# Filler matmuls on TensorE around the prologue's maxima-row step, and an early Silu activation on ScalarE at the end of the last attention stage

A Trainium2 kernel in raw Bass, reviewed for correctness before it was run.

## The reference

~~~python
import numpy as np
import jax
import jax.numpy as jnp
def _softmax(x, axis=-1):
    return jax.nn.softmax(x, axis=axis)
def _gelu(x):
    return jax.nn.gelu(x, approximate=True)
def _silu(x):
    return jax.nn.silu(x)
def _sigmoid(x):
    return jax.nn.sigmoid(x)
def _layernorm(x, axis=-1, eps=1e-05):
    m = jnp.mean(x, axis=axis, keepdims=True)
    v = jnp.var(x, axis=axis, keepdims=True)
    return (x - m) / jnp.sqrt(v + eps)
def _scatter_add(tgt, idx, src, axis=0):
    return tgt.at[idx].add(src)
def _segment_sum(src, seg, n):
    return jax.ops.segment_sum(src, seg, n)
kernel_name = 'mk_seq_postln_d1_jaxref_r8_3904c6'
def setup_inputs(seed: int=0):
    np.random.seed(seed)
    _w = jnp.asarray
    def _L0_attn_setup():
        import jax, jax.numpy as jnp
        import numpy as np
        D_MODEL, N_HEADS, BATCH, SEQ = (128, 16, 2, 256)
        def get_freqs(seq, n_dim):
            inv_freq = 1.0 / 10000.0 ** (jnp.arange(0, n_dim, 2, dtype=jnp.float32) / n_dim)
            pos = jnp.arange(seq, dtype=jnp.float32)
            return pos[:, None] * inv_freq[None, :]
        def rope(x, freq):
            cos = jnp.cos(freq)[None, :, None, :]
            sin = jnp.sin(freq)[None, :, None, :]
            x1, x2 = (x[..., ::2], x[..., 1::2])
            r1 = x1 * cos - x2 * sin
            r2 = x1 * sin + x2 * cos
            return jnp.stack([r1, r2], axis=-1).reshape(x.shape)
        key = jax.random.key(seed)
        ks = jax.random.split(key, 5)
        w_scale = 0.01
        return {'x': jax.random.normal(ks[0], (BATCH, SEQ, D_MODEL), dtype=jnp.float32), 'qw': jax.random.normal(ks[1], (D_MODEL, D_MODEL), dtype=jnp.float32) * w_scale, 'kw': jax.random.normal(ks[2], (D_MODEL, D_MODEL), dtype=jnp.float32) * w_scale, 'vw': jax.random.normal(ks[3], (D_MODEL, D_MODEL), dtype=jnp.float32) * w_scale, 'ow': jax.random.normal(ks[4], (D_MODEL, D_MODEL), dtype=jnp.float32) * w_scale}
    _L0_attn_in = _L0_attn_setup()
    def _L0_ffn_setup():
        import jax, jax.numpy as jnp
        import numpy as np
        B, S, D, F, E, K = (4, 256, 128, 512, 4, 2)
        key = jax.random.key(seed)
        k = jax.random.split(key, 6)
        x = jax.random.normal(k[0], (B, S, D), jnp.float32)
        router_w = jax.random.normal(k[1], (D, E), jnp.float32) * D ** (-0.5)
        router_b = jnp.zeros((E,), jnp.float32)
        w1 = jax.random.normal(k[2], (E, D, F), jnp.float32) * 0.02
        w3 = jax.random.normal(k[3], (E, D, F), jnp.float32) * 0.02
        w2 = jax.random.normal(k[4], (E, F, D), jnp.float32) * 0.02
        return {'x': x, 'router_w': router_w, 'router_b': router_b, 'w1': w1, 'w3': w3, 'w2': w2}
    _L0_ffn_in = _L0_ffn_setup()
    _d = {'L0_attn_x': _L0_attn_in['x'], 'L0_attn_qw': _L0_attn_in['qw'], 'L0_attn_kw': _L0_attn_in['kw'], 'L0_attn_vw': _L0_attn_in['vw'], 'L0_attn_ow': _L0_attn_in['ow'], 'L0_ffn_router_w': _L0_ffn_in['router_w'], 'L0_ffn_router_b': _L0_ffn_in['router_b'], 'L0_ffn_w1': _L0_ffn_in['w1'], 'L0_ffn_w3': _L0_ffn_in['w3'], 'L0_ffn_w2': _L0_ffn_in['w2']}
    _x0 = _d['L0_attn_x']
    _d['L0_attn_x'] = jax.random.normal(jax.random.fold_in(jax.random.key(seed), 1), (2, 1024, 128), dtype=_x0.dtype)
    del _x0
    return _d
def reference(L0_attn_x, L0_attn_qw, L0_attn_kw, L0_attn_vw, L0_attn_ow, L0_ffn_router_w, L0_ffn_router_b, L0_ffn_w1, L0_ffn_w3, L0_ffn_w2):
    def _L0_attn_ref(x, qw, kw, vw, ow):
        import jax, jax.numpy as jnp
        import numpy as np
        D_MODEL, N_HEADS, BATCH, SEQ = (128, 16, 2, 256)
        def get_freqs(seq, n_dim):
            inv_freq = 1.0 / 10000.0 ** (jnp.arange(0, n_dim, 2, dtype=jnp.float32) / n_dim)
            pos = jnp.arange(seq, dtype=jnp.float32)
            return pos[:, None] * inv_freq[None, :]
        def rope(x, freq):
            cos = jnp.cos(freq)[None, :, None, :]
            sin = jnp.sin(freq)[None, :, None, :]
            x1, x2 = (x[..., ::2], x[..., 1::2])
            r1 = x1 * cos - x2 * sin
            r2 = x1 * sin + x2 * cos
            return jnp.stack([r1, r2], axis=-1).reshape(x.shape)
        batch, seq, dim = x.shape
        n_heads = N_HEADS
        n_dim = dim // n_heads
        Q = (x @ qw).astype(jnp.float32).reshape(batch, seq, n_heads, n_dim)
        K = (x @ kw).astype(jnp.float32).reshape(batch, seq, n_heads, n_dim)
        V = (x @ vw).astype(jnp.float32).reshape(batch, seq, n_heads, n_dim)
        freq = get_freqs(seq, n_dim)
        Q = rope(Q, freq)
        K = rope(K, freq)
        Q = jnp.transpose(Q, (0, 2, 1, 3))
        K = jnp.transpose(K, (0, 2, 1, 3))
        V = jnp.transpose(V, (0, 2, 1, 3))
        scale = jnp.sqrt(jnp.float32(n_dim))
        score = jnp.einsum('bhqd,bhkd->bhqk', Q, K) / scale
        causal = jnp.tril(jnp.ones((1, 1, seq, seq), dtype=jnp.float32))
        score = score - 10000000000.0 * (1.0 - causal)
        score = score - jnp.max(score, axis=-1, keepdims=True)
        weights = jax.nn.softmax(score, axis=-1)
        attn = jnp.einsum('bhqk,bhkd->bhqd', weights, V)
        merged = jnp.transpose(attn, (0, 2, 1, 3)).reshape(batch, seq, dim)
        return (merged @ ow).astype(x.dtype)
    def _L0_ffn_ref(x, router_w, router_b, w1, w3, w2):
        import jax, jax.numpy as jnp
        import numpy as np
        B, S, D, F, E, K = (4, 256, 128, 512, 4, 2)
        b, s, d = x.shape
        T = b * s
        e = router_w.shape[1]
        xf = x.reshape(T, d)
        logits = xf @ router_w + router_b
        probs = jax.nn.softmax(logits, axis=-1)
        top_p, top_i = jax.lax.top_k(probs, K)
        top_p = top_p / jnp.sum(top_p, axis=-1, keepdims=True)
        gates = jnp.zeros((T, e), xf.dtype).at[jnp.arange(T)[:, None], top_i].add(top_p)
        h = jax.nn.silu(jnp.einsum('td,edf->etf', xf, w1)) * jnp.einsum('td,edf->etf', xf, w3)
        expert_out = jnp.einsum('etf,efd->etd', h, w2)
        out = jnp.einsum('te,etd->td', gates, expert_out)
        return out.reshape(b, s, d)
    x = L0_attn_x
    x = _layernorm(x + _L0_attn_ref(x, L0_attn_qw, L0_attn_kw, L0_attn_vw, L0_attn_ow), axis=-1)
    x = _layernorm(x + _L0_ffn_ref(x, L0_ffn_router_w, L0_ffn_router_b, L0_ffn_w1, L0_ffn_w3, L0_ffn_w2), axis=-1)
    return x
_drawn_inputs = setup_inputs
def setup_inputs(seed=0):
    import zlib
    import numpy as np
    out = dict(_drawn_inputs(seed))
    spreads = {'L0_ffn_router_b': (0.0, 0.8)}
    factors = {'L0_attn_qw': 8.0,
     'L0_attn_kw': 8.0,
     'L0_attn_vw': 8.0,
     'L0_attn_ow': 8.0,
     'L0_ffn_router_w': 8.0,
     'L0_ffn_w1': 6.408,
     'L0_ffn_w3': 6.392,
     'L0_ffn_w2': 6.372}
    for name, (base, spread) in spreads.items():
        noise = np.random.default_rng([zlib.crc32(name.encode()), seed]).standard_normal(out[name].shape)
        drawn = base * np.exp(spread * noise) if base else spread * noise
        out[name] = jnp.asarray(drawn.astype(out[name].dtype))
    for name, factor in factors.items():
        out[name] = (out[name] * factor).astype(out[name].dtype)
    return out
~~~

## The kernel before

This version passed the check below.

Parts that the change does not touch are left out, as marked.

~~~python
from contextlib import ExitStack
import numpy as np
import concourse.bass as bass
from concourse import mybir
F32 = mybir.dt.float32
F32R = mybir.dt.float32r
BF16 = mybir.dt.bfloat16
ALU = mybir.AluOpType
ACT = mybir.ActivationFunctionType
AX = mybir.AxisListType
P = 128
B, S, D = 2, 1024, 128
H = 16
DH = D // H
E, F = 4, 512
T = B * S
EPS = 1e-5
GH = 4
QD = P // GH
NG = H // GH
GROUPS = B * NG
CH = 512
NC = S // CH
CHUNKS = T // CH
TI = CH // P
NPR = 2
HR = P // NPR
QB = P // NPR
NB = CH // QB
KT = S // P
PARTS = 3
PRODUCTS = 6
Q_AT = ((2, 5, 1), (1, 6, 4), (0, 1, 1))
K_AT = ((0, 3, 1), (3, 6, 2), (4, 5, 1))
KROWS = PRODUCTS * DH
QROWS = KROWS + PARTS
MASKED = -1e30
LOWEST = -3e38
FT = F // P
UNITS = E * FT
def s_width(j, half):
    return min(CH, QB * (j + 1) - half * CH)
S_UNITS = [(j // NB, prs, j, half) for j in range(S // QB) for half in range(j // NB + 1)
           for prs in (((0, 1),) if NPR * s_width(j, half) <= CH else ((0,), (1,)))]
def t_off(c, kt):
    return P * max(0, kt - TI * c)
def t_heads(c, kt):
    return 2 if CH - t_off(c, kt) > CH // 2 else GH
T_TILES = [(c, kt) for c in range(NC) for kt in range(TI * (c + 1))]
T_UNITS = [(c, kt, h) for c, kt in T_TILES for h in range(GH // t_heads(c, kt))]
T_END = [sum(u[:2] in T_TILES[:t + 1] for u in T_UNITS) for t in range(len(T_TILES))]
NS = len(S_UNITS)
NT = len(T_UNITS)
SEG_S = [sum(u[0] == c for u in S_UNITS) for c in range(NC)]
SEG_T = [sum(u[0] == c for u in T_UNITS) for c in range(NC)]
NPV = len(T_TILES)
SB = 3
TB = 2
HB = 4
PB = 4
C_STEPS = 16
C_AT = [2 + 16 * r // 14 for r in range(C_STEPS)]
PROJ_FIRST = 4
PROJ_AT = (5, 9)
V_AT = 3
T_AT, PV_AT = (25, 27, 28, 30, 31, 33), (31, 33, 35, 37)
LATE_STEPS = 7
LATE_AT = [(0, at) for at in (2, 4, 6, 8, 14, 16, 18, 20, 22, 24, 29, 32, 36)] \
    + [(1, at) for at in (2, 4, 6, 8, 10, 12, 14, 16, 18, 21, 24, 27, 30, 33, 36)]
assert len(LATE_AT) == LATE_STEPS * 4
S_LATE, S_EARLY = 0, 2
MROWS_AT, MROWS0_AT = 2, 9
PV_LAG, PV_LAG_LAST = 2, 3
E_LAST = 3
WARM = (CH - QB, CH - QB, P)
RES_FROM = 2
def stage_plan(with_s, with_t):
    s_units = S_UNITS if with_s else []
    t_units = [(u, 0) for u in T_UNITS[T_END[0]:]] if with_t else []
    def s_work(units):
        return sum(60 + len(prs) * s_width(j, half) for _, prs, j, half in units)
    def t_work(units):
        return sum(60 + t_heads(c, kt) * (CH - t_off(c, kt)) for (c, kt, _), _ in units)
    plan = []
    done_s = 0
    if not with_t:
        for unit in s_units:
            if done_s in PROJ_AT:
                plan.append(("P", PROJ_FIRST + 2 + PROJ_AT.index(done_s)))
            if done_s == V_AT:
                plan.append(("V", CHUNKS - 1))
            if done_s in T_AT:
                plan.append(("T", *T_UNITS[T_AT.index(done_s)], 1))
            if done_s in PV_AT:
                plan.append(("PV", 0, PV_AT.index(done_s), 1))
            plan.append(("S", *unit))
            done_s += 1
            if done_s == SEG_S[0] + 3:
                plan.append(("MROWS", 0))
        return [(*step, 0) if step[0] == "MROWS" else step for step in plan + [("OCOPY", 0, 1), ("END",)]]
    lag = PV_LAG_LAST
    def pv(t):
        c, kt = T_TILES[t]
        return [("PV", c, kt, 0)] + ([("OCOPY", c, 0)] if kt == TI * (c + 1) - 1 else [])
    for x, ((c, kt, h), ahead) in enumerate(t_units):
        at = T_UNITS.index((c, kt, h)) + NT * ahead
        plan.append(("T", c, kt, h, ahead))
        if not with_s and at in C_AT:
            plan.append(("C", C_AT.index(at)))
        part = min(1, t_work(t_units[S_LATE:x + 1]) / max(1, t_work(t_units[S_LATE:len(t_units) - S_EARLY])))
        while done_s < len(s_units) and s_work(s_units[:done_s + 1]) <= part * s_work(s_units):
            plan.append(("S", *s_units[done_s]))
            done_s += 1
        if with_t and at - lag + 1 in T_END:
            plan += pv(T_END.index(at - lag + 1))
        if with_t and at == MROWS_AT:
            plan.append(("MROWS", NC - 1))
        if with_s and with_t and at == MROWS0_AT:
            plan.append(("MROWS", 0))
    assert done_s == len(s_units)
    if not with_s:
# ... lines 122 to 126 left out
    uses = iter(range(len(plan)))
    return [(*step, next(uses)) if step[0] == "MROWS" else step for step in plan]
STEADY_ORDER = "sstsmtssspsttssspssttssppssttsspmssttsspssttsspssttssspssttsspssttsspsttpp"
FIRST_ORDER = "ssssmsssssssststsstsstsssttsspssttsspmsttssspssttsspssttsspssttppp"
def steady_plan(order, done=0):
    s_units, small = iter(S_UNITS), iter([("MROWS", NC - 1), ("MROWS", 0)])
    t_units = iter([(*u, 0) for u in T_UNITS[T_END[done]:]] + [(*u, 1) for u in T_UNITS[:T_END[0]]])
    tiles, use, plan = iter(T_TILES[done + 1 if done else 0:]), iter(range(len(order))), []
# ... lines 135 to 147 left out
PROLOGUE = stage_plan(True, False)
STEADY = steady_plan(STEADY_ORDER)
assert [sum(x[0] == k for x in STEADY) for k in ("S", "T", "PV", "MROWS")] == [NS, NT, NPV, 2]
FIRST = steady_plan(FIRST_ORDER, done=TI - 1)
LAST = stage_plan(False, True)
STAGES = [PROLOGUE, FIRST] + [STEADY] * (GROUPS - 2) + [LAST]
JOBS = [(s, step) for s, plan in enumerate(STAGES) for step in plan if step[0] in ("S", "MROWS")]
JOB = {x: i for i, x in enumerate(JOBS)}
NJOBS = len(JOBS)
LAST_JOBS = sum(s < GROUPS for s, _ in JOBS)
def last_score(s, c):
    return JOB[s, ("S", *S_UNITS[sum(SEG_S[:c + 1]) - 1])]
PIECE = 3 * E * F // (GROUPS - 2)
assert NPV % PB == 0
W2_LAG = 3
EO_STEP = FT - 1 + W2_LAG
TR_STEP = EO_STEP + UNITS - FT + 3
STAT_STEP = TR_STEP
VAR_STEP = STAT_STEP + 2
RSTD_STEP = VAR_STEP + 1
Z_STEP = RSTD_STEP + 1
RDEN_STEP = 9
HEAD = Z_STEP + 1 - UNITS
PE_NEXT = {1: 3, 6: 10, 8: 13, 14: 18}
DVE_NEXT = {0: 1, 1: 3, 2: 4, 3: 5, 5: 8, 7: 11, 9: 13, 10: 14, 11: 15, 13: 17, 14: 18}
ACT_NEXT = {7: 11, 8: 12, 12: 16}
POOL_NEXT = {3: 6}
def next_steps(n, i, table):
    at = i * UNITS + n
    return [(ch, r) for ch in range(1, CHUNKS) for r, step in table.items() if (ch - 1) * UNITS + step == at]
assert C_STEPS <= UNITS and STAT_STEP < EO_STEP + 1 + UNITS
def transformer_block(nc, x_tok, x_feat, qw, kw, vw, ow, router_w, router_b, w_all,
                      cos_t, sin_t, ident_d, mask_d, tri_d, out):
    nc.disable_value_cache = True
    ctx = ExitStack()
    with ctx:
        def sb(name, shape, dt=F32):
            return ctx.enter_context(nc.sbuf_tensor(name, shape, dt))
        def sem(name):
            return ctx.enter_context(nc.semaphore(name))
        def ps(name, *banks):
            return ctx.enter_context(nc.psum_tensor(name, [P, *banks, CH], F32))
        low = [ps(f"bank{i}") for i in range(2)]
        t_bank = [ps(f"t_bank{i}", 2) for i in range(TB)]
        o_bank, small_bank = ps("o_bank"), ps("small_bank")
        bank = [*low, *(t[:, i, :] for t in t_bank for i in range(2)), o_bank, small_bank]
        job_bank = [low[0], low[1], small_bank]
        def halves(ch, e):
# ... lines 196 to 199 left out
        q_dram = nc.dram_tensor("q_scratch", (B * H * DH, PRODUCTS, S), BF16).ap()
        k_dram = nc.dram_tensor("k_scratch", (B * H * DH, PRODUCTS, S), BF16).ap()
        z_dram = nc.dram_tensor("zeros", (PARTS, S), BF16).ap()
        g_dram = nc.dram_tensor("gate_scratch", (CHUNKS, E, CH), F32).ap()
        den_dram = nc.dram_tensor("den_scratch", (B, H, S), F32).ap()
        rden_dram = nc.dram_tensor("rden_scratch", (B, H, S), F32).ap()
        turns_sb = sb("turns_sb", [P, 2, S])
        cos_sb, sin_sb = turns_sb[:, 0, :], turns_sb[:, 1, :]
        ident, ident_b = sb("ident", [P, P]), sb("ident_b", [P, P], BF16)
        tri = sb("tri", [P, 2, E * E])
        wqk = sb("wqk", [P, 4, D])
        wv, wo = sb("wv", [P, D]), sb("wo", [P, D])
        rw, rb = sb("rw", [P, E]), sb("rb", [P, E])
        xT = sb("xT", [P, T])
        x_res = sb("x_res", [P, T // P, D])
        w_raw = sb("w_raw", [P, PIECE])
# ... lines 216 to 219 left out
        q_flat = [sb(f"q_op{u}", [P, NPR * S], F32R) for u in range(2)]
        q_op = [flat[:, :].bitcast(BF16).rearrange("p (c k i q) -> p c k i q", c=NC, i=2, q=QB) for flat in q_flat]
        k_flat = [sb(f"k_op{u}", [P, NPR * S // 2], F32R) for u in range(2)]
        k_op = [flat[:, :].bitcast(BF16).rearrange("p (r t) -> p r t", r=NPR) for flat in k_flat]
        v_op = [sb(f"v_op{u}", [P, KT, GH, QD]) for u in range(2)]
        num = sb("num", [P, PB, GH, CH])
        early = num[:, 0:PB - 1, :, :].rearrange("p i h t -> p (i h t)").bitcast(BF16)\
            .rearrange("p (n r t) -> p n r t", n=2 * CHUNKS, r=PARTS)
        x_slots = x_res[:, :, :].rearrange("p i d -> p (i d)").rearrange("p (n t) -> p n t", t=CH)
        late_turn = [(x_slots[:, 0, :], x_slots[:, 1, :]), (x_slots[:, 2, :], x_slots[:, 3, :]),
                     (by_cos[:, 0, :], by_sin[:, 0, :]), (by_cos[:, 1, :], by_sin[:, 1, :])]
        late_third = roped[:, :, :].rearrange("p n t -> p (n t)").bitcast(BF16).rearrange("p (n t) -> p n t", t=CH)
        def rope_part(n, r):
            if n < 2 * NC:
                return early[:, n, r, :]
            if r == PARTS - 1:
                return late_third[:, n - PROJ_FIRST, :]
            return late_turn[n - PROJ_FIRST][1].bitcast(BF16)[:, r * CH:(r + 1) * CH]
        maxima = sb("maxima", [P, 2, NPR, S // QB])
        neg_max, rest = sb("neg_max", [P, NPR, NB]), sb("rest", [P, NPR, NB])
        max_part = [sb(f"max_part{c}", [P, PARTS, NPR, NB], BF16) for c in range(NC)]
        max_rows = [sb(f"max_rows{c}", [NPR * PARTS * NB, P], BF16) for c in range(NC)]
        o_sb = [sb(f"o_sb{i}", [P, S]) for i in range(2)]
        o_all, rden_all, den_sb = xT, sb("rden_all", [P, T]), sb("den_sb", [P, B, P])
        v_tok = sb("v_tok", [P, T // P, D])
        mg_t, x1_w, x1_tw, resid = (sb(n, [P, CH]) for n in ("mg_t", "x1_w", "x1_tw", "resid"))
        causal, masked_s = resid, (x1_tw, mg_t, x1_w)
        x1_hi = [q_flat[0][:, ch * CH:(ch + 1) * CH] for ch in range(CHUNKS)]
        x1_lo = [k_flat[ch // 2][:, ch % 2 * CH:(ch % 2 + 1) * CH] for ch in range(CHUNKS)]
        stats, y_stats = (sb(n, [P, TI, 6]) for n in ("stats", "y_stats"))
        mv, y_mv = (sb(n, [P, TI, 2]) for n in ("mv", "y_mv"))
        veps, rstd, y_veps, y_rstd = (sb(n, [P, TI]) for n in ("veps", "rstd", "y_veps", "y_rstd"))
        minus_half = sb("minus_half", [P, TI])
        logits = sb("logits", [P, TI, E])
        gt, ge = sb("gt", [P, TI, E, E]), sb("ge", [P, TI, E, E])
        rank, chosen = sb("rank", [P, TI, E]), sb("chosen", [P, TI, E])
        top, gate_w, second = sb("top", [P, TI]), sb("gate_w", [P, TI, E]), sb("second", [P, TI])
        gates, gates_t = sb("gates", [P, E, TI]), sb("gates_t", [E * TI, P])
        hid_hi, hid_lo = q_flat[1][:, :].rearrange("p (n t) -> p n t", n=HB), sb("hid_lo", [P, HB, CH], F32R)
        hid, silu_sb, gated = num[:, 0, :, :], num[:, 1, 0:2, :], num[:, 1, 2:4, :]
        sum_t = num[:, 2, 0, :]
        z_sb = num[:, 2, 1, :].rearrange("p (i d) -> p i d", i=TI)
        gate_rows = [turns_sb[:, :, :].rearrange("p n (h t) -> p (n h) t", t=CH), num[:, 3, :, :]]
        ld_v, ld_res, ld_small = (sem(n) for n in ("ld_v", "ld_res", "ld_small"))
        ld_proj = [sem(f"ld_proj_{x}") for x in "qk"]
        ld_tab = [sem(f"ld_tab{c}") for c in range(NC)]
        ld_x = [sem(f"ld_x{ch}") for ch in range(CHUNKS)]
        ld_w = sem("ld_w")
        zeros_stored = sem("zeros_stored")
        ops_filled = sem("ops_filled")
        q_loaded = [[sem(f"q_loaded{u}{c}") for c in range(NC)] for u in range(2)]
        k_loaded = [[sem(f"k_loaded{u}{c}") for c in range(NC)] for u in range(2)]
        v_laid = [sem(f"v_laid{u}") for u in range(2)]
        rot_ready, proj_ready, turned, roped_ready, rest_ready = (sem(n) for n in (
            "rot_ready", "proj_ready", "turned", "roped_ready", "rest_ready"))
        part_ready = [sem(f"part_ready{r}") for r in range(PARTS)]
        late_turned, late_step, late_ready = sem("late_turned"), sem("late_step"), sem("late_ready")
        parts_stored = [[sem(f"parts_stored{i}{x}") for x in "qk"] for i in range(CHUNKS)]
        v_proj, v_cleared, v_copied = (sem(n) for n in ("v_proj", "v_cleared", "v_copied"))
        job_ready, job_read = sem("job_ready"), sem("job_read")
        t_ready, t_exped = sem("t_ready"), sem("t_exped")
        masked, pv_done, o_copied = sem("masked"), sem("pv_done"), sem("o_copied")
        heads_in = [[sem(f"heads_in{b}{i}") for i in range(2)] for b in range(B)]
        den_stored = [[sem(f"den_stored{b}{i}") for i in range(2)] for b in range(B)]
        den_loaded, den_turned, rden_stored, rden_loaded = ([sem(f"{n}{b}") for b in range(B)] for n in (
            "den_loaded", "den_turned", "rden_stored", "rden_loaded"))
        max_split, max_joined, split_step, ident_cast = sem("max_split"), sem("max_joined"), sem("split_step"), sem("ident_cast")
        rows_loaded = [sem(f"rows_loaded{c}") for c in range(NC)]
        dve_step = sem("dve_step")
        w_split, w_hi_done, causal_cleared = sem("w_split"), sem("w_hi_done"), sem("causal_cleared")
# ... lines 290 to 305 left out
        def load_q(eng, n, u, c):
            for h in range(GH):
                pr, i = divmod(h, 2)
                at = (n * GH + h) * DH
                eng.dma_start(q_op[u][i * HR:i * HR + KROWS, c, pr * NB:(pr + 1) * NB, i, :],
                              q_dram[at:at + DH, :, c * CH:(c + 1) * CH].rearrange("d r t -> (d r) t"))\
                    .then_inc(q_loaded[u][c], 16)
                if n > 1 and pr == 0:
                    eng.dma_start(q_op[u][i * HR + KROWS:i * HR + QROWS, c, :, i, :], z_dram)\
                        .then_inc(q_loaded[u][c], 16)
# ... lines 316 to 322 left out
        def _(sp):
            sp.dma_start(wqk[:, 0, :], qw).then_inc(ld_proj[0], 16)
            sp.dma_start(xT[0:P // 2, 0:CH], x_feat[0:P // 2, 0:CH]).then_inc(ld_x[0], 16)
            for ch in range(1, CHUNKS):
                sp.dma_start(xT[:, ch * CH:(ch + 1) * CH], x_feat[:, ch * CH:(ch + 1) * CH]).then_inc(ld_x[ch], 16)
                if ch == 1:
                    sp.dma_start(wv[:, :], vw).then_inc(ld_v, 16)
                    load_table(sp, 1)
            sp.sem_inc(out_stored, 16)
            sp.wait_ge(causal_cleared, 1)
            for dst, src in ((ident[:, :], ident_d), (causal[:, CH - QB:CH], mask_d)):
                sp.dma_start(dst, src).then_inc(ld_small, 16)
            sp.wait_ge(ops_filled, 1)
            sp.dma_start(z_dram, q_op[0][0:PARTS, 0, 0:NB, :, :].rearrange("p k i q -> p (k i q)"))\
                .then_inc(zeros_stored, 16)
            def store(n):
                ch, is_k = divmod(n, 2)
                b, c = divmod(ch, NC)
                dram = k_dram if is_k else q_dram
                for part, (first, end, step) in enumerate((Q_AT, K_AT)[is_k]):
# ... lines 343 to 345 left out
                    else:
                        sp.wait_ge(late_ready, n - PROJ_FIRST + 1)
                    sp.dma_start(dram[b * P:(b + 1) * P, first:end:step, c * CH:(c + 1) * CH],
                                 rope_part(n, part).unsqueeze(1).broadcast_to([P, copies, CH]))\
# ... lines 350 to 380 left out
            def gather_heads(n):
                b, g = divmod(n, NG)
                sp.wait_ge(o_copied, 1 + NC * (n + 1))
                for h in range(GH):
                    at = g * QD + h * DH
# ... lines 386 to 466 left out
        def _(pool):
# ... lines 468 to 475 left out
            def late_block(k):
# ... lines 477 to 480 left out
                if r == 0:
                    pool.wait_ge(late_turned, at + 1)
                    ins = pool.tensor_tensor(by_cos, by_cos, cos_sb[:, cols], ALU.mult)
                if r == 1:
# ... lines 485 to 487 left out
                if k == LATE_STEPS - 1:
                    pool.wait_ge(part_ready[2], PROJ_FIRST)
                if r == 2:
                    ins = pool.tensor_tensor(by_cos, by_cos, by_sin, ALU.add)
# ... lines 492 to 502 left out
            pool.memset(k_op[1][:, :, :], 1.0).then_inc(ops_filled, 1)
            pool.memset(minus_half[:, :], -0.5).then_inc(ops_filled, 1)
            def lay_v(g, b, u):
                pool.tensor_copy(v_op[u][:, :, :, 0:DH],
# ... lines 507 to 558 left out
            pool.wait_ge(v_cleared, 4)
            pool.wait_ge(v_copied, NC)
            lay_v(0, 0, 0)
            stage(PROLOGUE, -1, 0)
            for n in range(GROUPS - 1):
                stage(STAGES[n + 1], n, 1 - n % 2, split=n > 0)
            def between(ch, r, first=False):
                if r == 3:
                    pool.wait_ge(c_var, ch + 1)
                    pool.tensor_tensor(rstd[:, :], veps[:, :], minus_half[:, :], ALU.pow).then_inc(c_rstd, 1)
            def experts(ch, n):
                if 1 <= n <= UNITS and not (ch == CHUNKS - 1 and n == UNITS):
# ... lines 571 to 575 left out
                if n == RSTD_STEP:
                    pool.wait_ge(f_var, ch + 1)
                    pool.tensor_tensor(y_rstd[:, :], y_veps[:, :], minus_half[:, :], ALU.pow).then_inc(f_rstd, 1)
            pool.wait_ge(ops_filled, 5)
            stage(LAST, GROUPS - 1, 0)
            for n in range(E_LAST, HEAD):
                experts(0, n)
# ... lines 583 to 594 left out
        def _(act):
            act.dma_start(wqk[:, 2, :], kw).then_inc(ld_proj[1], 16)
            act.dma_start(xT[P // 2:P, 0:CH], x_feat[P // 2:P, 0:CH]).then_inc(ld_x[0], 16)
            load_table(act, 0)
            for credit in (c_hi, o_copied):
# ... lines 600 to 606 left out
            def copy_v(ch):
                act.wait_ge(v_proj, ch + 1)
                act.activation(v_tok[:, ch * TI:(ch + 1) * TI, :].rearrange("p k d -> p (k d)"),
                               bank[2][:, :], ACT.Copy).then_inc(v_copied, 1)
            def second_part(n):
                act.wait_ge(rest_ready, n + 1)
# ... lines 613 to 616 left out
            def copy_turns(n):
                act.wait_ge(proj_ready, n + 1)
                pair, at = 3 + 2 * (n % 2), n - PROJ_FIRST
                act.activation(late_turn[at][0], bank[pair][:, :], ACT.Copy)
                act.activation(late_turn[at][1], bank[pair + 1][:, :], ACT.Copy).then_inc(late_turned, 1)
            for n in range(2):
                first_part(n)
# ... lines 624 to 632 left out
            act.wait_ge(ld_small, 16 * 2)
            act.activation(ident_b[:, :], ident[:, :], ACT.Copy).then_inc(ident_cast, 1)
            copy_turns(5)
            copy_v(3)
            act.wait_ge(roped_ready, PROJ_FIRST)
            copy_turns(6)
            copy_turns(7)
            for ch in range(NC):
                for stored in parts_stored[ch]:
                    act.wait_ge(stored, PARTS * 16)
            act.sem_inc(t_exped, TB)
            def stage(plan, n, split=False):
                scale = float(DH) ** -0.5
                for step in plan:
                    if split and step == ("T", 1, 0, 0, 0):
                        act.wait_ge(ld_w, n * 16)
                        act.activation(w_hi[:, bass.ds((n - 1) * PIECE, PIECE)], w_raw[:, :], ACT.Copy)\
                            .then_inc(w_hi_done, 1)
                    if step[0] == "T":
                        _, c, kt, h, ahead = step
                        k = NT * (n + ahead) + T_UNITS.index((c, kt, h))
                        t = NPV * ahead + T_TILES.index((c, kt))
                        off, heads = t_off(c, kt), t_heads(c, kt)
                        act.wait_ge(t_ready, k + 1)
                        if h == 0:
                            act.wait_ge(pv_done, NPV * n + t + 1)
                        each = heads // 2
                        act.activation(num[:, t % PB, :, off:CH].rearrange("p (k i) t -> p i k t", i=2)[:, :, h:h + each, :],
                                       t_bank[k % TB][:, :, 0:each * (CH - off)]
                                       .rearrange("p i (k t) -> p i k t", k=each),
                                       ACT.Exp, scale=scale).then_inc(t_exped, 1)
                    if step[0] == "OCOPY":
                        _, c, ahead = step
                        act.wait_ge(pv_done, PB + NPV * (n + ahead) + (TI if c == 0 else NPV))
                        g = n + ahead
                        if g > 1 and c == 0:
                            act.wait_ge(heads_in[(g - 2) // NG][g % 2], 16 * GH * ((g - 2) % NG // 2 + 1))
                            act.wait_ge(den_stored[(g - 2) // NG][g % 2], 16 * ((g - 2) % NG // 2 + 1))
                        act.activation(o_sb[g % 2][:, c * CH:(c + 1) * CH], o_bank[:, :], ACT.Copy).then_inc(o_copied, 1)
                        if RES_FROM <= n < RES_FROM + CHUNKS and c == 0:
                            ch = n - RES_FROM
                            if ch == 0:
                                for stored in parts_stored[NC]:
                                    act.wait_ge(stored, PARTS * 16)
                            act.dma_start(x_res[:, ch * TI:(ch + 1) * TI, :],
                                          x_tok[ch * CH:(ch + 1) * CH, :].rearrange("(t p) d -> p t d", p=P))\
                                .then_inc(ld_res, 16)
                    if step[0] == "C" and step[1] == 12:
                        between(0, 0, 0, step[1])
                    if step[0] == "E":
                        experts_hi(0, step[1])
                        experts_silu(0, step[1])
            for n in range(-1, GROUPS - 1):
                stage(STAGES[n + 1], n, split=n > 0)
            def between(ch, b, c, r):
                turns = bank[7]
                if r == 7:
                    act.wait_ge(c_x1t, 1 + ch + 1)
                    act.activation(x1_hi[ch], turns[:, :], ACT.Copy).then_inc(c_hi, 1)
                if r == 8:
                    act.wait_ge(c_log, 1 + ch)
                    act.wait_ge(c_lo, 1 + ch + 1)
                    act.wait_ge(f_y, (ch - 1) * E + 1)
                    act.activation(x1_tw[:, :], turns[:, :], ACT.Copy).then_inc(c_x1s, 1)
# ... lines 697 to 706 left out
            def experts_silu(ch, n):
                if n < UNITS:
                    act.wait_ge(f_ab, ch * UNITS + n + 1)
                    act.wait_ge(f_hid, ch * UNITS + n + 1)
                    act.activation(silu_sb[:, n % 2, :], bank[2 * (n % 2)][:, :], ACT.Silu).then_inc(f_silu, 1)
            stage(LAST, GROUPS - 1)
            def both(n, i):
                if n >= UNITS:
# ... lines 715 to 719 left out
                for ch, r in next_steps(n, i, ACT_NEXT):
                    between(ch, ch // NC, ch % NC, r)
            for n in range(E_LAST, HEAD):
                both(n, 0)
# ... lines 724 to 733 left out
        def _(dve):
# ... lines 735 to 795 left out
            def stage(plan, s):
# ... lines 797 to 799 left out
                for step in plan:
                    if step[0] == "S":
                        _, c, prs, j, half = step
                        width = s_width(j, half)
                        if s > 0 and c not in seen:
                            seen.add(c)
                            dve.wait_ge(max_split, NC * (s - 1) + c + 1)
                        job = JOB[s, step]
                        dve.wait_ge(job_ready, job + 1)
# ... lines 809 to 850 left out
            def between(ch, r, first=False):
                C_CHAIN = 1 + 2 * TI + 12
# ... lines 853 to 920 left out
                if r == 14:
                    dve.wait_ge(g_turned, ch + 1)
                    dve.wait_ge(g_stored, 16 * ch)
                    dve.tensor_copy(gates_t[:, :], bank[7][0:E * TI, 0:P]).then_inc(g_copied, 1)
            def experts(ch, n):
                if n < UNITS:
# ... lines 927 to 937 left out
                if n >= EO_STEP and (n - EO_STEP) % FT == 0 and n < EO_STEP + UNITS:
# ... lines 939 to 943 left out
                    for k, half in enumerate(halves(ch, e)):
                        dve.tensor_tensor(gated[:, e % 2, half], bank[4 + e % 2][:, half], gate_rows[ch % 2][:, e, half],
                                          ALU.mult).then_inc(f_eo, 1)
                if n > EO_STEP and (n - EO_STEP) % FT == 1 and n < EO_STEP + 1 + UNITS:
                    e = (n - EO_STEP) // FT
                    for k, half in enumerate(halves(ch, e)):
# ... lines 950 to 954 left out
                if n in (STAT_STEP, STAT_STEP + 1):
                    for i in range(TI // 2 * (n - STAT_STEP), TI // 2 * (n - STAT_STEP + 1)):
                        k = i * P // halves(ch, E - 1)[0].stop
                        if i * P == halves(ch, E - 1)[k].start:
                            dve.wait_ge(f_tr, ch + 1 + k)
                        dve.bn_stats(y_stats[:, i, :], bank[6 + k][:, i * D:(i + 1) * D]).then_inc(f_step, 1)
                if (ch, n) == (0, RDEN_STEP):
                    turn_den(B - 1)
                if n == VAR_STEP:
                    variance(f_step, ch * (2 * TI), f_var, y_stats, y_mv, y_veps)
                if n == Z_STEP:
                    dve.wait_ge(out_stored, ch * 16 + 16)
                    dve.wait_ge(f_rstd, ch + 1)
                    for k, half in enumerate(halves(ch, E - 1)):
                        normalise(lambda i: bank[6 + k][:, i * D:(i + 1) * D], lambda i: z_sb[:, i, :], f_z,
                                  y_mv, y_rstd, range(half.start // P, half.stop // P))
            dve.wait_ge(ld_small, 16 * 6)
            dve.wait_ge(ld_res, 16 * CHUNKS)
            stage(LAST, GROUPS)
            for n in range(E_LAST, HEAD):
                experts(0, n)
# ... lines 976 to 987 left out
        def _(pe):
            pe.wait_ge(causal_cleared, 1)
            for width in WARM:
                pe.matmul(o_bank[:, 0:width], causal[:, 0:P], causal[:, 0:width], start=True, stop=True)
            for credit in (c_y, c_log, c_x1t):
                pe.sem_inc(credit, 1)
            def project(n):
                ch, is_k = divmod(n, 2)
                if 2 <= n < PROJ_FIRST + 2:
                    pe.wait_ge(turned, n - 1)
                if n >= PROJ_FIRST + 2:
                    pe.wait_ge(late_turned, n - PROJ_FIRST - 1)
                if not is_k:
                    pe.wait_ge(ld_x[ch], 16 if ch else 32)
                for turn in range(2):
                    if ch == 0:
                        pe.wait_ge(rot_ready if turn else ld_proj[is_k], is_k + 1 if turn else 16)
                    ins = pe.matmul(bank[3 + 2 * (n % 2) + turn][:, :], wqk[:, 2 * is_k + turn, :],
                                    xT[:, ch * CH:(ch + 1) * CH], start=True, stop=True)
                ins.then_inc(proj_ready, 1)
            def project_v(ch):
                if ch == 0:
                    pe.wait_ge(ld_v, 16)
                else:
                    pe.wait_ge(ld_x[ch], 16)
                    pe.wait_ge(v_copied, ch)
                for i in range(TI):
                    ins = pe.matmul(bank[2][:, i * D:(i + 1) * D],
                                    xT[:, ch * CH + i * P:ch * CH + (i + 1) * P], wv[:, :], start=True, stop=True)
                ins.then_inc(v_proj, 1)
            for n in range(3):
                project(n)
            project_v(0)
            project(3)
            project_v(1)
            project(4)
            project_v(2)
            project(5)
            pe.sem_inc(pv_done, PB)
            def stage(plan, s, u, turn_u):
                n = s - 1
                v = 1 - u
                seen = set()
                def once(semaphore, value, key):
                    if key not in seen:
                        seen.add(key)
                        pe.wait_ge(semaphore, value)
                for step in plan:
                    if step[0] == "S":
                        _, c, prs, j, half = step
                        once(q_loaded[u][c], (16 * GH) + (turn_u - 1) * (16 * (GH + 2)), ("q", c))
                        once(k_loaded[u][half], turn_u * (16 * 2), ("k", half))
                        lo, width = half * CH, s_width(j, half)
                        pe.wait_ge(job_read, JOB[s, step] + 1)
                        for i, pr in enumerate(prs):
                            ins = pe.matmul(ring(s, step)[:, i * width:(i + 1) * width],
                                            q_op[u][:, c, pr * NB + j % NB, :, :].rearrange("p i q -> p (i q)"),
                                            k_op[u][:, pr, lo:lo + width], start=True, stop=True)
                        ins.then_inc(job_ready, 1)
                    if step[0] == "P":
                        project(step[1])
                    if step[0] == "V":
                        project_v(step[1])
                    if plan is PROLOGUE and step == ("T", 0, 0, 0, 1):
                        pe.wait_ge(v_copied, CHUNKS)
                        pe.wait_ge(late_turned, 2 * CHUNKS - PROJ_FIRST)
                    if step[0] == "T":
                        _, c, kt, h, ahead = step
                        w = u if ahead else v
                        k = NT * (n + ahead) + T_UNITS.index((c, kt, h))
                        off, heads = t_off(c, kt), t_heads(c, kt)
                        once(rows_loaded[c], (n + ahead + 1) * (16 * 2), ("m", c, ahead))
                        pe.wait_ge(t_exped, k + 1)
                        each = heads // 2
                        width = CH - off
                        for pr in range(h, h + each):
                            for i in range(2):
                                rows = slice(i * HR, (i + 1) * HR)
                                ins = pe.matmul(t_bank[k % TB][:, i, (pr - h) * width:(pr - h + 1) * width]
                                                .rearrange("p (j q) -> p j q", q=QB),
                                                k_op[w][rows, pr, kt * P:(kt + 1) * P],
                                                q_op[w][rows, c, pr * NB + off // QB:(pr + 1) * NB, i, :],
                                                start=True, stop=True, tile_position=(i * HR, 0))
                        ins.then_inc(t_ready, 1)
                    if step[0] == "PV":
# ... lines 1073 to 1077 left out
                        if kt == 0:
                            pe.wait_ge(o_copied, 1 + NC * g + c)
                        pe.wait_ge(t_exped, TB + NT * g + T_END[t])
                        if kt >= TI * c:
                            pe.wait_ge(masked, NC * TI * g + kt + 1)
                        for h in range(GH):
                            ins = pe.matmul(o_bank[h * QD:(h + 1) * QD, off:CH], v_op[w][:, kt, h, :],
                                            num[:, t % PB, h, off:CH], start=kt == 0, stop=kt == TI * (c + 1) - 1,
                                            tile_position=(0, h * QD))
                        ins.then_inc(pv_done, 1)
                    if step[0] == "MROWS":
                        _, c, use = step
                        g = s if (c == 0 or plan is PROLOGUE) else n
                        if plan is PROLOGUE:
                            pe.wait_ge(ident_cast, 1)
                        pe.wait_ge(max_split, NC * g + c + 1)
                        pe.wait_ge(job_read, JOB[s, step] + (SB if s == GROUPS else 1))
                        pe.matmul(ring(s, step)[0:NPR * PARTS * NB, 0:P],
                                  max_part[c][:, :, :, :].rearrange("p r i j -> p (r i j)"), ident_b[:, :],
                                  start=True, stop=True).then_inc(job_ready, 1)
                    if step[0] == "C":
                        between(0, step[1] - 1, first=True)
                    if step[0] == "E":
                        if step[1] == 0:
# ... lines 1102 to 1106 left out
            def between(ch, r, first=False):
                turns = bank[0] if first else bank[7]
                if r == 14:
                    pe.wait_ge(c_done, 1 + 2 * ch + 2)
                    pe.wait_ge(job_read, SB + NJOBS)
                    pe.transpose(bank[7][0:E * TI, 0:P], gates[:, :, :].rearrange("p e t -> p (e t)"), ident[:, :])\
                        .then_inc(g_turned, 1)
                if r == 1:
# ... lines 1115 to 1117 left out
                    for i in range(TI):
                        ins = pe.matmul(turns[:, i * D:(i + 1) * D], mg_t[:, i * P:(i + 1) * P], wo[:, :],
                                        start=True, stop=True)
                    ins.then_inc(c_y, 1)
                if r == 6:
# ... lines 1123 to 1183 left out
def kernel(**inputs):
# ... lines 1185 to 1207 left out
    args = [nc.dram_tensor(f"in_{n}", a.shape, mybir.dt.from_np(a.dtype), kind="ExternalInput").ap()
            for n, a in arrays.items()]
    out = nc.dram_tensor("out_tokens", (T, D), F32, kind="ExternalOutput").ap()
# ... lines 1211 to 1214 left out
~~~

## The change

The change is meant to hide two fixed costs. In the prologue, TensorE issues `FILL = 3` full-width matmuls before the maxima-row transpose, so that the array stays busy and its clock stays up while that step waits. In the last stage, ScalarE runs a tiny Silu into a scratch tile just before the final `OCOPY`, so the switch from the Exp table happens while the engine would otherwise wait for `pv_done`. Neither result is meant to be used.

~~~diff
--- before.py
+++ after.py
@@ -72,8 +72,9 @@
 MROWS_AT, MROWS0_AT = 2, 9
 PV_LAG, PV_LAG_LAST = 2, 3
 E_LAST = 3
 WARM = (CH - QB, CH - QB, P)
+FILL = 3
 RES_FROM = 2
 def stage_plan(with_s, with_t):
     s_units = S_UNITS if with_s else []
     t_units = [(u, 0) for u in T_UNITS[T_END[0]:]] if with_t else []
@@ -249,8 +250,9 @@
         stats, y_stats = (sb(n, [P, TI, 6]) for n in ("stats", "y_stats"))
         mv, y_mv = (sb(n, [P, TI, 2]) for n in ("mv", "y_mv"))
         veps, rstd, y_veps, y_rstd = (sb(n, [P, TI]) for n in ("veps", "rstd", "y_veps", "y_rstd"))
         minus_half = sb("minus_half", [P, TI])
+        silu_first = sb("silu_first", [P, TI])
         logits = sb("logits", [P, TI, E])
         gt, ge = sb("gt", [P, TI, E, E]), sb("ge", [P, TI, E, E])
         rank, chosen = sb("rank", [P, TI, E]), sb("chosen", [P, TI, E])
         top, gate_w, second = sb("top", [P, TI]), sb("gate_w", [P, TI, E]), sb("second", [P, TI])
@@ -662,8 +664,10 @@
                                        .rearrange("p i (k t) -> p i k t", k=each),
                                        ACT.Exp, scale=scale).then_inc(t_exped, 1)
                     if step[0] == "OCOPY":
                         _, c, ahead = step
+                        if plan is LAST and c == NC - 1:
+                            act.activation(silu_first[:, :], minus_half[:, :], ACT.Silu)
                         act.wait_ge(pv_done, PB + NPV * (n + ahead) + (TI if c == 0 else NPV))
                         g = n + ahead
                         if g > 1 and c == 0:
                             act.wait_ge(heads_in[(g - 2) // NG][g % 2], 16 * GH * ((g - 2) % NG // 2 + 1))
@@ -1032,8 +1036,12 @@
                     if key not in seen:
                         seen.add(key)
                         pe.wait_ge(semaphore, value)
                 for step in plan:
+                    if plan is PROLOGUE and step[0] == "MROWS":
+                        pe.wait_ge(late_turned, 2 * CHUNKS - PROJ_FIRST - 1)
+                        for _ in range(FILL):
+                            pe.matmul(bank[3][:, :], ident[:, :], xT[:, 0:CH], start=True, stop=True)
                     if step[0] == "S":
                         _, c, prs, j, half = step
                         once(q_loaded[u][c], (16 * GH) + (turn_u - 1) * (16 * (GH + 2)), ("q", c))
                         once(k_loaded[u][half], turn_u * (16 * 2), ("k", half))
~~~

## The check

The check is the build for the chip, then a run in the instruction-level simulator with its race detector on. The run must end, and the outputs must be finite and agree with the reference within bounds. The ways it can end:

A. it passes
B. a data race: two accesses to the same memory (SBUF, PSUM or DRAM) that nothing orders, a PSUM bank conflict among them
C. a semaphore race: a wait that different increments can meet, or an increment or clear that is not ordered with a wait and can change what the wait sees
D. deadlock or hang: instructions wait on each other for ever, whether the build finds the cycle, the simulator stops, or the run times out
E. NaN or inf turns up in an output or on the way
F. wrong values: finite, but they differ from the reference by more than the check allows
G. a read of memory that was never written or still holds another tile's data, or an access out of bounds
H. the build refuses the kernel: no space, an operand or instruction that the hardware rules do not allow, or a check of the builder such as low-precision accumulation
I. the chip stops the program with an error

## The review, before the run

**Bank 3, the riskiest place.** `bank` is low 0 and 1, then t_bank0 as 2 and 3, t_bank1 as 4 and 5, o_bank as 6 and small_bank as 7. So `bank[3]` is `t_bank[0][:, 1, :]`.
- Projections use `3 + 2 * (n % 2) + turn`. Even n takes banks 3 and 4; odd n takes banks 5 and 6.
- The last projection into bank 3 is n = 6, and `copy_turns(6)` on ScalarE reads it.
- The new wait is `2 * CHUNKS - PROJ_FIRST - 1` = 8 - 4 - 1 = 3. `late_turned` rises once per `copy_turns`, in the order 4, 5, 6, 7, so 3 means `copy_turns(6)` has ended.
- The increment sits on the second activation, which reads bank 4. The bank 3 read precedes it on the same in-order engine, and `project(6)` already relies on this pattern.
- `copy_turns(7)` may still be running, but it reads banks 5 and 6.
- VectorE's reads for n < 4 are closed by `pe.wait_ge(turned, n - 1)` before projections 4 and 5.
- `copy_v` reads bank 2, and score jobs use banks 0, 1 and 7. No reader meets the fill.

**After the fill.** The next writer of bank 3 is T unit k = 0 on the same engine. It has offset 0, width 512 and `start=True`, so it overwrites the whole bank. ScalarE reads only after `t_ready`. No fill value survives.

**Deadlock.** `SEG_S[0]` is 4 + 8 = 12, so the only prologue MROWS follows 15 score units.
- `project(6)` is placed at 5 units, `project(7)` at 9 and `project_v(3)` at 3. All are issued before the new wait.
- `copy_turns(6)` also sits behind `act.wait_ge(roped_ready, PROJ_FIRST)`. Units 12 to 14 are j = 8 and need `q_loaded[0][1]` and `k_loaded[0][1]`. Those loads need ropes 2 and 3 finished and stored.
- By the time TensorE reaches the wait, nothing ScalarE needs for `copy_turns(6)` lies behind it.
- The later wait for 4 is unchanged, and ScalarE alone raises the semaphore.

**`ident` operand.** TensorE has no direct wait on `ld_small` here. ScalarE waits `ld_small` at 32 before the `ident_b` cast, and that comes before `copy_turns(6)` in its program. The third `late_turned` therefore carries the ordering.

**`xT` operand.** `project(0)` waited 32 on `ld_x[0]`. `xT` is reused as `o_all`, but `gather_heads(0)` waits `o_copied` at 1 + 2 = 3. That needs two OCOPYs, hence PV matmuls that follow the fill on TensorE. The overwrite is ordered after the reads.

**Shapes.** Both operands are fp32: stationary 128×128, moving 128×512, output one bank. The Trainium skill page "PSUM — Partial Sum Buffer" limits one matmul output to one bank, and this fits exactly. `start` and `stop` are both set, so no accumulation group stays open.

**`minus_half` on ScalarE.** GpSimd writes it with a memset before `lay_v` and its stages. PV on TensorE depends on GpSimd's later `lay_v` output, and ScalarE has waited on many `pv_done` counts before the last OCOPY. The chain GpSimd to TensorE to ScalarE orders the read. GpSimd's own later reads do not conflict.

**`silu_first`.** Only ScalarE writes it, once, and nothing reads it. It takes 16 bytes per partition. The visible tensors, with an allowance for the hidden ones, come to about 205 KB of roughly 213 KB, so space should hold, although the hidden declarations cannot be counted exactly.

**Activation table.** "ScalarE: Activation LUTs" says the back end places a load before every activation that needs one, and Copy is in every set. In LAST all T units precede the OCOPY of c = 1, because its last PV lags by 3. No Exp follows to be disturbed, and Silu(-0.5) is finite.

**Plan identity.** `plan is PROLOGUE` is already used on TensorE, and ScalarE calls `stage(LAST, GROUPS - 1)`. Each new branch fires once.

The place that deserves the least trust is the reuse of bank 3 under a wait of 3 rather than 4. The bank arithmetic closes it.

A 93%, B 2%, C 0.5%, D 1.5%, E 0.5%, F 0.5%, G 0.5%, H 1%, I 0.5%.

Forecast: A

## The result

The version passed the check. It also gave the right result on a Trainium2 chip.

## An earlier try

An earlier version of this change failed with a data race:

~~~text
PsumBankConflict: PSUM bank conflict (core 0): PE WRITE(t_bank0) and the earlier Activation READ(t_bank0) both use PSUM bank 2, partitions 0-31, and nothing orders them: the earlier instruction is Activation instruction #25 and engine PE is only synchronized with Activation instructions through #24. Two engines may not access one 2048-byte PSUM bank within the same 32-partition quadrant at the same time, reads included and whether or not their bytes overlap (here partitions 0-127 on Activation and 0-127 on PE): the bank is one single-ported RAM per partition and the hardware does not arbitrate. On trn2 the NEFF runs to completion and NRT reports TRAINIUM_NC_ERROR_TYPE_PSUM_COLLISION (NRT_EXEC_COMPLETED_WITH_ERR, code 1004), a colliding read can return corrupted data and a colliding Activation or DVE write is mostly dropped; measured for every pairing of a PE write, an Activation read or write and a DVE read or write in one block, clean across quadrants and across banks. Order the two with a semaphore wait, or put them on different banks. (neuron-cc's scheduler fences such pairs, in a pass concourse does not run; Tile serializes the accesses to each PSUM bank.)
[cut]
~~~

From that version to this one:

~~~diff
--- before.py
+++ after.py
@@ -67,19 +67,19 @@
 LATE_STEPS = 7
 LATE_AT = [(0, at) for at in (2, 4, 6, 8, 14, 16, 18, 20, 22, 24, 29, 32, 36)] \
     + [(1, at) for at in (2, 4, 6, 8, 10, 12, 14, 16, 18, 21, 24, 27, 30, 33, 36)]
 assert len(LATE_AT) == LATE_STEPS * 4
 S_LATE, S_EARLY = 0, 2
 MROWS_AT, MROWS0_AT = 2, 9
 PV_LAG, PV_LAG_LAST = 2, 3
 E_LAST = 3
 WARM = (CH - QB, CH - QB, P)
-FILL_ROWS, FILL_FROM, FILL_WIDTH = 2, 29, QB * 3
+FILL = 3
 RES_FROM = 2
 def stage_plan(with_s, with_t):
     s_units = S_UNITS if with_s else []
     t_units = [(u, 0) for u in T_UNITS[T_END[0]:]] if with_t else []
     def s_work(units):
         return sum(60 + len(prs) * s_width(j, half) for _, prs, j, half in units)
     def t_work(units):
         return sum(60 + t_heads(c, kt) * (CH - t_off(c, kt)) for (c, kt, _), _ in units)
     plan = []
@@ -1030,30 +1030,23 @@
             pe.sem_inc(pv_done, PB)
             def stage(plan, s, u, turn_u):
                 n = s - 1
                 v = 1 - u
                 seen = set()
                 def once(semaphore, value, key):
                     if key not in seen:
                         seen.add(key)
                         pe.wait_ge(semaphore, value)
-                def fill(width):
-                    pe.matmul(bank[2][:, 0:width], ident[:, :], xT[:, 0:width], start=True, stop=True)
-                units = 0
                 for step in plan:
                     if plan is PROLOGUE and step[0] == "MROWS":
-                        pe.wait_ge(v_copied, CHUNKS - 1)
-                        for _ in range(FILL_ROWS):
-                            fill(CH)
-                    if plan is PROLOGUE and step[0] == "S":
-                        units += 1
-                        if units > FILL_FROM:
-                            fill(FILL_WIDTH)
+                        pe.wait_ge(late_turned, 2 * CHUNKS - PROJ_FIRST - 1)
+                        for _ in range(FILL):
+                            pe.matmul(bank[3][:, :], ident[:, :], xT[:, 0:CH], start=True, stop=True)
                     if step[0] == "S":
                         _, c, prs, j, half = step
                         once(q_loaded[u][c], (16 * GH) + (turn_u - 1) * (16 * (GH + 2)), ("q", c))
                         once(k_loaded[u][half], turn_u * (16 * 2), ("k", half))
                         lo, width = half * CH, s_width(j, half)
                         pe.wait_ge(job_read, JOB[s, step] + 1)
                         for i, pr in enumerate(prs):
                             ins = pe.matmul(ring(s, step)[:, i * width:(i + 1) * width],
                                             q_op[u][:, c, pr * NB + j % NB, :, :].rearrange("p i q -> p (i q)"),
~~~

## Which parts matter

Each of these was run through the same check:

- the change without its part at lines 1036 to 1036 (from `if step[0] == "S":`) of the kernel before: passed the check

## Why

**Bank 3 and its last reader.** The fill writes `bank[3][:, :]`, which is the second half of `t_bank[0]`. Projection n uses banks `3 + 2 * (n % 2) + turn`, so even n takes 3 and 4, and odd n takes 5 and 6. The last projection into bank 3 is n = 6, read by `copy_turns(6)` on ScalarE. The new wait is `2 * CHUNKS - PROJ_FIRST - 1` = 8 - 4 - 1 = 3. `late_turned` rises once per late projection, in the order 4, 5, 6, 7, so 3 means `copy_turns(6)` is done. Its increment is on the read of bank 4, which follows the read of bank 3 on the same engine. `copy_turns(7)` may still run, but on banks 5 and 6.

The margin is one count. Before this point `project(7)` has already waited for 2, so a wait of 2 here would add nothing and would leave `copy_turns(6)` unordered against the fill. A wait of 3 with bank 5 as target would likewise leave `copy_turns(7)` unordered. Neither slip was run.

**The earlier try.** It filled `bank[2]` after `pe.wait_ge(v_copied, CHUNKS - 1)`. That is 3, so it covers `copy_v(0)` to `copy_v(2)`. But `project_v(3)` is already issued at `V_AT = 3`, before the MROWS step, and its reader `copy_v(3)` reads bank 2. Nothing ordered that read before the fill.

The message fits. TensorE was synchronized through Activation instruction #24 and the conflict was with #25. `project(7)` had waited for `late_turned` at 2, which is the end of `copy_turns(5)`, and `copy_v(3)` is the next ScalarE activation in code order.

The earlier version had a second fill site, before each prologue score unit from the 30th on. By then T unit k = 2 (at `T_AT` 28) has written `t_bank[0]`, and that fill had no wait of its own. It looks unsafe too. In that case an Exp for k = 1 would stand between the last synchronized activation and the conflicting one, so the adjacent numbers point to `copy_v(3)`. No run isolates the two sites. The present version drops the second site and changes both the bank and the wait at the first.

**After the fill.** The next writer of bank 3 is T unit k = 0, on TensorE, with offset 0 and width 512. Its `start=True` overwrites the whole bank, and ScalarE reads it only after `t_ready`. No fill value survives.

**The operands.** The fill stands before `pe.wait_ge(ident_cast, 1)`, so that wait does not protect `ident`. ScalarE waits for `ld_small` at 32 before the `ident_b` cast, which precedes `copy_turns(6)`, so the third `late_turned` carries the order. `xT[:, 0:CH]` was waited for by `project(0)`. It is reused as `o_all`, but `gather_heads(0)` first waits for `o_copied` at 3, and that takes PV matmuls issued later on TensorE.

**No cycle.** TensorE waits at the fill. What `copy_turns(6)` needs from TensorE, projection 6 and `project_v(3)` included, was issued at 5 and 3 score units, while MROWS follows 12 + 3 = 15.

**The Silu.** `silu_first` has one writer and no reader. `minus_half` is set by a GpSimd memset long before the last `OCOPY`. All T units of `LAST` precede that step, so no Exp of a T unit follows. The version without the TensorE part passed, so the Silu part holds alone. The fill without the Silu was not run.

No shown run gives timing, so whether the two waits got shorter is not settled.

## On a chip

The version also gave the right result on a Trainium2 chip, so the values held in that run too. What stays open is the gain: no timing is shown, and whether three matmuls keep the array's clock up depends on the activity window of about 3.4 µs that "TensorE: Matmul & The Clock Gate" in the Trainium skill describes as free-running.

## The review in hindsight

The review forecast A, and that is the result. The deciding step was to map `bank[3]` to projection parity, find that n = 6 is the last projection into it, and show that a `late_turned` of 3 ends exactly `copy_turns(6)` while `copy_turns(7)` reads banks 5 and 6. That is the question on which the earlier try failed: there the count stopped one short of the last reader of its bank. The review also saw that `ident` is ordered through ScalarE's program and not through a direct wait on TensorE.

One flaw is real but harmless. The figure of "about 205 KB of roughly 213 KB" for space is stated without its sum and leans on an allowance for declarations that are left out. The build settled the question, not that estimate.

## What to carry to other kernels

When filler work is aimed at a PSUM bank that is idle only for a while, list every earlier use of that bank and find the last access in program order on each other engine. Then compute which semaphore count proves that access finished. A wait for "all but the last" leaves the last one open, so check whether that one uses the same bank: here 3 of 4 was enough for bank 3, while in the earlier try 3 of 4 was one short for bank 2. Discarded results do not relax the rule, since by the race message above two engines on one bank and quadrant conflict even when one only reads.
